# Macaron block: feed-forward, gated attention, feed-forward, with layer norms

A Trainium2 kernel in Tile, and a series of changes to it. Each change is traced through the code, then its result is given.

`Plan` records engine calls, derives predecessors from overlapping accesses to each tile, simulates five engines in `order`, and issues the calls by start time inside `tc.manual_schedule()`. For tiles that share a tag, `order` also makes each op in the new tile's `heads` follow all `users` of the tile whose slot it takes. Setup loads the weights through staging tiles on the sync and scalar queues and splits them into high and low parts, so that `mm3` forms each product from three matmuls on the PE. The loop over `NB` merges the attention of one batch with the feed-forward units of its neighbours, evacuating PSUM with scalar and vector work. Running maxima in `run` are tested at the end, and a slower path runs under `tc.If(redo > 0)`.

## The inputs

The reference program's inputs, by name, type and shape:

~~~text
L0_attn_x: float32 [32, 512, 256]
L0_attn_Wq: float32 [256, 256]
L0_attn_Wk: float32 [256, 256]
L0_attn_Wv: float32 [256, 256]
L0_attn_Wf: float32 [256, 256]
L0_attn_g_norm_w: float32 [64]
L0_attn_Wo: float32 [256, 256]
L0_ffn_m1: float32 [256, 64]
L0_ffn_m2: float32 [64, 16, 64]
L0_ffn_mb: float32 [16, 64]
L0_ffn_w1: float32 [256, 16, 64]
L0_ffn_w2: float32 [64, 16, 256]
L0_ffn_b2: float32 [256]
~~~

## The kernel

This version passes the check below. Parts that the changes do not touch are left out, as marked.

~~~python
from contextlib import ExitStack
import concourse.bass as bass
import concourse.tile as tile
from concourse import mybir
from concourse._compat import with_exitstack
F32 = mybir.dt.float32
F32R = mybir.dt.float32r
BF16 = mybir.dt.bfloat16
I32 = mybir.dt.int32
AF = mybir.ActivationFunctionType
ALU = mybir.AluOpType
AX = mybir.AxisListType
PSUM = bass.MemoryType.PSUM
P = 128
LN_EPS = 1e-5
NORM_EPS = 1e-5
ROUND = 1.5 * 2.0**14
ROUND2 = 1.5 * 2.0**24
BIG = 2.0**120
F_MAX = 2.0**36
E_MAX = 2.0**98
NLV = 7
SF = 0
SE = NLV + 1
NSLOT = NLV + 2
def _tables():
    import numpy as np
    i = np.arange(P)[:, None]
    t = np.arange(P)[None, :]
    cum = np.zeros((P, 4, P), np.float32)
    cum[:, 0] = i <= t
# ... lines 32 to 58 left out
def _late(ap, lv):
    names = "abc"[: len(ap.shape) - 1]
    outer = " ".join(names)
    h = 1 if lv == 0 else 1 << (lv - 1)
    v = ap.rearrange(f"{outer} (n u h) -> {outer} n u h", u=2, h=h)
    idx = tuple([slice(None)] * (len(names) + 1) + [0 if lv == 0 else 1])
    return v[idx]
class _Engine:
    def __init__(self, plan, name, real):
        self.plan, self.name, self.real = plan, name, real
    def __getattr__(self, method):
        def record(*args, **kw):
            self.plan.record(self.name, method, getattr(self.real, method), args, kw)
        return record
class Plan:
    LATENCY = 70.0
    DMA_LATENCY = 2000.0
    def __init__(self, nc):
        self.ops = []
        self.preds = []
        self.rank = []
        self.touched = {}
        self.users = {}
        self.heads = {}
        self.slots = {}
        self.at = None
        for name in ("tensor", "vector", "scalar", "gpsimd", "sync"):
            setattr(self, name, _Engine(self, name, getattr(nc, name)))
    @staticmethod
    def free_range(ap):
        dims = list(ap.ap)
        row = dims[0][0]
        first = ap.offset % row if row else ap.offset
        return first, first + sum(abs(s) * (n - 1) for s, n in dims[1:])
    @staticmethod
    def width(ap):
        n = 1
        for k in list(ap.shape)[1:]:
            n *= k
        return n
    def cost(self, engine, method, out, ins, kw, accum):
        if engine == "sync":
            return 60.0
        if method in ("memset", "preload_act_table_set"):
            return 200.0
        n = max(self.width(a) for a in [out, *ins] if a is not None)
        in_psum = any(a.space == PSUM for a in [out, *ins])
        ptrs = sum(self.width(a) == 1 for a in ins) + accum
# ... lines 107 to 124 left out
    def record(self, engine, method, call, args, kw):
        i = len(self.ops)
        is_ap = lambda a: isinstance(a, bass.AP)
        aps = [a for a in args if is_ap(a)] + [a for k, a in kw.items() if k != "out" and is_ap(a)]
        outs, ins = [], []
        if "out" in kw:
            outs.append(kw["out"])
            ins = aps
        elif aps:
            outs.append(aps[0])
            ins = aps[1:]
        accum = kw.get("accum_out")
        if accum is not None:
            outs.append(accum)
            ins = [a for a in ins if a is not accum]
        preds = set()
        for ap, writes in [(a, False) for a in ins] + [(a, True) for a in outs]:
            if ap.space not in (PSUM, bass.MemoryType.SB):
                continue
            t = ap.tensor.name
            lo, hi = (0, 1 << 30) if ap.space == PSUM else self.free_range(ap)
            if t not in self.touched:
                self.touched[t] = []
                self.users[t] = set()
                meta = ap.tensor
                self.heads[t] = []
                self.slots.setdefault((meta.tag, meta.tag_meta.bufs), []).append(t)
            n_preds = len(preds)
            kept = []
            for lo2, hi2, w2, j in self.touched[t]:
                if (writes or w2) and lo <= hi2 and lo2 <= hi:
                    preds.add(j)
                    if writes and lo <= lo2 and hi2 <= hi:
                        continue
                kept.append((lo2, hi2, w2, j))
            if len(preds) == n_preds:
                self.heads[t].append(i)
            kept.append((lo, hi, writes, i))
            self.touched[t] = kept
            self.users[t].add(i)
        preds.discard(i)
        dur = self.cost(engine, method, outs[0] if outs else None, ins, kw, accum is not None)
        self.ops.append((engine, call, args, kw, dur))
        self.preds.append(preds)
        self.rank.append(i)
    def order(self):
        import heapq
        n = len(self.ops)
        for (_, bufs), tiles in self.slots.items():
            for old, new in zip(tiles, tiles[bufs:]):
                for i in self.heads[new]:
                    self.preds[i] |= self.users[old] - {i}
        succ = [[] for _ in range(n)]
        left = [len(p) for p in self.preds]
        for i, p in enumerate(self.preds):
            for j in p:
                succ[j].append(i)
        names = ["tensor", "vector", "scalar", "gpsimd", "sync"]
        idx = {e: k for k, e in enumerate(names)}
        clock = [0.0] * len(names)
        avail = [[] for _ in names]
        future = [[] for _ in names]
        ready = [0.0] * n
        start = [0.0] * n
        for i in range(n):
            if not left[i]:
                heapq.heappush(future[idx[self.ops[i][0]]], (0.0, self.rank[i], i))
        done = 0
        while done < n:
            best, at = None, None
            for k in range(len(names)):
                if avail[k]:
                    s = clock[k]
                elif future[k]:
                    s = max(clock[k], future[k][0][0])
                else:
                    continue
                if at is None or s < at:
                    best, at = k, s
            if best is None:
                stuck = [i for i in range(n) if left[i]]
                raise ValueError(f"no order: {[self.ops[i][2][:1] for i in stuck[:3]]}")
            k = best
            while future[k] and future[k][0][0] <= at:
                _, r, i = heapq.heappop(future[k])
                heapq.heappush(avail[k], (r, i))
            _, i = heapq.heappop(avail[k])
            start[i] = at
            dur = self.ops[i][4]
            clock[k] = at + dur
            end = at + dur + (self.DMA_LATENCY if k == 4 else 0)
            for j in succ[i]:
                kj = idx[self.ops[j][0]]
                ready[j] = max(ready[j], end + (0.0 if kj == k and k != 4 else self.LATENCY))
                left[j] -= 1
                if not left[j]:
                    heapq.heappush(future[kj], (ready[j], self.rank[j], j))
            done += 1
        self.start = start
        return sorted(range(n), key=lambda i: (start[i], i))
    def issue(self, tc):
        with tc.manual_schedule():
            for i in self.order():
                _, call, args, kw, _ = self.ops[i]
                call(*args, **kw)
@with_exitstack
def macaron_kernel(
# ... lines 232 to 242 left out
    mb: bass.AP,
    w1: bass.AP,
    w2: bass.AP,
    b2: bass.AP,
    cum_d: bass.AP,
    causal_d: bass.AP,
    pick_d: bass.AP,
    ident_d: bass.AP,
    tri_d: bass.AP,
    am_d: bass.AP,
    out: bass.AP,
):
    nc = plan = Plan(tc.nc)
    NB, T, DM = x.shape
    H, DK = 4, 64
    NP = H // 2
    NCH = T // P
    KC = DM // P
    D1, D2 = mb.shape
    FF = D1 * D2
    NFC = FF // P
    DL = m1.shape[1]
    TU = 2 * P
    NU = T // TU
    G = 512 // D2
    def bc(ap, axis, n):
        a = ap.unsqueeze(axis)
        shape = list(a.shape)
        shape[axis] = n
        return a.to_broadcast(shape)
    cp = ctx.enter_context(tc.tile_pool(name="const", bufs=1))
    fast = ctx.enter_context(ExitStack())
    def pool(stack, name, bufs=1, psum=False):
        if psum:
            return stack.enter_context(tc.tile_pool(name=name, bufs=bufs, space=PSUM))
        return stack.enter_context(tc.tile_pool(name=name, bufs=bufs))
# ... lines 279 to 283 left out
    def load_x(b):
        t = sp.tile([P, NCH, DM], F32, tag="x", name=f"x_{b}", bufs=4)
        nc.sync.dma_start(out=t, in_=x[b].rearrange("(c p) d -> p c d", p=P))
        xs[b] = t
    def split(name, shape, src_load, tag, pool, bufs=1):
        st = pool.tile(shape, F32, tag=tag, name=f"st_{name}", bufs=bufs)
        src_load(st)
        hl = cp.tile([shape[0], 2] + shape[1:], F32R, tag=name, name=f"{name}_hl")
        nc.scalar.copy(hl[:, 0], st)
        nc.vector.tensor_sub(hl[:, 1], st, hl[:, 0])
        return hl
    ident = cp.tile([P, P], F32, tag="ident", name="ident")
    nc.sync.dma_start(out=ident, in_=ident_d)
    load_x(0)
    m1_hl = split(
        "m1", [P, KC, 2, DL],
        lambda st: [
            nc.sync.dma_start(out=st[:, :, u, :], in_=m1.rearrange("(kc p) l -> p kc l", p=P))
            for u in range(2)
        ], "xT", fp, 3,
    )
    m2_st = fp.tile([P, FF], F32, tag="hT", name="m2_st", bufs=2)
    for u in range(2):
        nc.sync.dma_start(out=m2_st[u * DL : (u + 1) * DL], in_=m2.rearrange("l a b -> l (a b)"))
    m2_a = cp.tile([P, FF], F32R, tag="m2a", name="m2_a")
    nc.scalar.copy(m2_a, m2_st)
    m2_b = cp.tile([DL + 2, FF], F32R, tag="m2b", name="m2_b")
    nc.vector.tensor_sub(m2_b[0:DL], m2_st[0:DL], m2_a[0:DL])
    mb_st = fp.tile([DL + 2, FF], F32, tag="hT", name="mb_st", bufs=2)
    mb_hi = fp.tile([DL + 2, FF], F32R, tag="eqT", name="mb_hi", bufs=3)
    for r in range(2):
        nc.sync.dma_start(
            out=mb_st[DL + r : DL + r + 1], in_=mb.rearrange("a b -> (a b)").unsqueeze(0)
        )
    rows = slice(DL, DL + 2)
    nc.scalar.copy(mb_hi[rows], mb_st[rows])
    sel = cp.tile([DL + 2, 1], F32, tag="sel", name="sel")
    nc.sync.dma_start(out=sel[rows], in_=ident_d[1:3, 2:3])
    nc.vector.scalar_tensor_tensor(
        m2_b[rows], mb_st[rows], sel[rows], mb_hi[rows], ALU.mult, ALU.subtract
    )
    sgn = cp.tile([DL + 2, 1], F32, tag="sgn", name="sgn")
    nc.vector.tensor_scalar(sgn[rows], sel[rows], 2.0, -1.0, ALU.mult, ALU.add)
    nc.vector.tensor_scalar(m2_b[rows], m2_b[rows], sgn[rows], None, ALU.mult)
    pick_f = kp.tile([P, P], F32, tag="aw", name="pick_f", bufs=5)
    nc.scalar.dma_start(out=pick_f, in_=pick_d)
    pick = cp.tile([P, P], BF16, tag="pick", name="pick")
    nc.vector.tensor_copy(pick, pick_f)
    w1_hl = split(
        "w1", [P, KC, FF],
        lambda st: nc.scalar.dma_start(out=st, in_=w1.rearrange("(kc p) a b -> p kc (a b)", p=P)),
        "hT", fp, 2,
    )
    w2_v = w2.rearrange("b (c u) m -> u b c m", u=2)
    w2_hl = split(
        "w2", [P, NFC, DM],
        lambda st: [
            nc.scalar.dma_start(out=st[u * D2 : (u + 1) * D2], in_=w2_v[u]) for u in range(2)
        ], "hT", fp, 2,
    )
    hb2 = cp.tile([P, DM], F32, tag="hb2", name="hb2")
    nc.scalar.dma_start(out=hb2, in_=b2.unsqueeze(0).to_broadcast([P, DM]))
    nc.vector.tensor_scalar_mul(hb2, hb2, 0.5)
    def proj(w):
        return lambda st: nc.sync.dma_start(out=st, in_=w.rearrange("(kc p) e -> p kc e", p=P))
    wq_hl = split("wq", [P, KC, DM], proj(wq), "qT", sp)
    wk_hl = split("wk", [P, KC, DM], proj(wk), "kT", sp)
    def load_vf(st):
        nc.sync.dma_start(out=st[:, :, 0:DM], in_=wv.rearrange("(kc p) e -> p kc e", p=P))
        nc.sync.dma_start(out=st[:, :, DM:], in_=wf.rearrange("(kc p) e -> p kc e", p=P))
    wvf_hl = split("wvf", [P, KC, 2 * DM], load_vf, "v", sp)
    gw = cp.tile([P, 1], F32, tag="gw", name="gw")
    for u in range(2):
        nc.sync.dma_start(out=gw[u * DK : (u + 1) * DK], in_=g_norm_w.unsqueeze(1))
    def load_wo(st):
        nc.sync.dma_start(out=st, in_=wo.rearrange("(kc p) e -> p kc e", p=P))
        nc.vector.tensor_scalar(st, st, gw, None, ALU.mult)
    wo_hl = split("wo", [P, KC, DM], load_wo, "ktok", sp)
    cum_st = sp.tile([P, 4, P], F32, tag="L", name="cum_st")
    nc.sync.dma_start(out=cum_st, in_=cum_d)
    cum = cp.tile([P, 4, P], F32R, tag="cum", name="cum")
    nc.scalar.copy(cum, cum_st)
    causal = cp.tile([P, P], F32, tag="causal", name="causal")
    nc.sync.dma_start(out=causal, in_=causal_d)
    one = cp.tile([P, 1], F32, tag="one", name="one")
    nc.gpsimd.memset(one, 1.0)
    eighth = cp.tile([P, 2], F32, tag="eighth", name="eighth")
# ... lines 371 to 373 left out
    run = cp.tile([P, 8], F32, tag="run", name="run")
    nc.gpsimd.memset(run, 0.0)
    eqs, lr2s = [], []
    for n in range(2):
        t = cp.tile([P, D1, D2], BF16, tag=f"eq{n}", name=f"eq{n}")
        nc.gpsimd.memset(t.rearrange("p g d -> p (g d)"), 1.0)
        eqs.append(t)
        t = cp.tile([DL + 2, TU], F32R, tag=f"lr2{n}", name=f"lr2{n}")
        nc.gpsimd.memset(t.bitcast(F32), 1.0)
        lr2s.append(t)
    st = ps_s.tile([P, 2, NP, 2, DK], F32, tag="st", name="st")
    nc.vector.memset(st.rearrange("p i a u m -> p (i a u m)"), 0.0)
    def inv_sqrt(pool, var, n, scale, eps, name):
        v = pool.tile([P, n], F32, tag="rs_v", name=f"rsv_{name}", bufs=2)
        nc.vector.tensor_scalar(v, var, scale, eps, ALU.mult, ALU.add)
        return newton(pool, v, n, name)
    def newton(pool, v, n, name):
        y = pool.tile([P, n], F32, tag="rs_y", name=f"rsy_{name}", bufs=2)
        a = pool.tile([P, n], F32, tag="rs_a", name=f"rsa_{name}", bufs=2)
        nc.scalar.activation(y, v, AF.Ln)
        nc.scalar.activation(y, y, AF.Exp, scale=-0.5)
        nc.vector.tensor_mul(a, y, y)
        nc.vector.scalar_tensor_tensor(a, a, -0.5, v, ALU.mult, ALU.mult)
        nc.vector.scalar_tensor_tensor(y, a, 1.5, y, ALU.add, ALU.mult)
        return y
    def norm(xt, pool, name):
        st = pool.tile([P, NCH, 6], F32, tag="ln_st", name=f"st_{name}", bufs=2)
        mv = pool.tile([P, NCH, 2], F32, tag="ln_mv", name=f"mv_{name}", bufs=2)
        for c in range(NCH):
            nc.vector.bn_stats(st[:, c, :], xt[:, c, :])
            nc.vector.bn_aggr(mv[:, c, :], st[:, c, :])
        return mv, inv_sqrt(pool, mv[:, :, 1], NCH, 1.0, LN_EPS, name)
    def norm_transposed(xt, mv, rstd, c0, hi, lo, psum, tag, name):
        pt = psum.tile([P, KC, 2, P], F32, tag=tag, name=f"pxT_{name}")
        for n in range(2):
            c = c0 + n
            xn = kp.tile([P, DM], F32, tag="xn", name=f"xn_{name}_{c}", bufs=2)
            nc.vector.tensor_scalar(
                xn, xt[:, c, :], mv[:, c, 0:1], rstd[:, c : c + 1], ALU.subtract, ALU.mult
            )
            for kc in range(KC):
                nc.tensor.transpose(pt[:, kc, n, :], xn[:, kc * P : (kc + 1) * P], ident)
        ptv = pt.rearrange("p k n t -> p k (n t)")
        nc.scalar.copy(hi, ptv)
        nc.vector.tensor_sub(lo, ptv, hi)
    def mm3(o, ws, xs_, first=True, last=True, **kw):
        n = len(ws)
        for i in range(n):
            (wh, wl), (xh, xl) = ws[i], xs_[i]
            for j, (a, b_) in enumerate(((wh, xh), (wh, xl), (wl, xh))):
                nc.tensor.matmul(
                    o, a, b_, start=(first and i == 0 and j == 0),
                    stop=(last and i == n - 1 and j == 2), **kw,
                )
    n_eq, n_lr = [0], [0]
    def ffn_a(unit):
        xt, name, u, lnorm = unit["x"], unit["name"], unit["u"], unit["norm"]
        if u == 0:
            lnorm.append(norm(xt, fp, name))
            yield 0
        mv, rstd = lnorm[0]
        c0 = u * 2
        nm = f"{name}_{u}"
        xT = fp.tile([P, 2, KC, TU], F32R, tag="xT", name=f"xT_{nm}", bufs=3)
# ... lines 438 to 441 left out
        pl = ps_m.tile([P, TU], F32, tag="ps", name=f"pl_{nm}")
        mm3(
            pl, [(m1_hl[:, 0, kc].rearrange("p u l -> p (u l)"),
                  m1_hl[:, 1, kc].rearrange("p u l -> p (u l)")) for kc in range(KC)],
            [(xT[:, 0, kc], xT[:, 1, kc]) for kc in range(KC)],
        )
        lr = fp.tile([P, TU], F32R, tag="lr", name=f"lr_{nm}", bufs=2)
# ... lines 449 to 454 left out
        eqT = fp.tile([P, NFC, TU], BF16, tag="eqT", name=f"eqT_{nm}", bufs=3)
        unit["eqT"] = eqT
        for n in range(2):
            eq = eqs[n_eq[0] % 2]
            n_eq[0] += 1
            for hf in range(FF // 512):
                pm = ps_m.tile([P, G, D2], F32, tag="ps", name=f"pm_{nm}_{n}_{hf}")
# ... lines 462 to 466 left out
                mx = fp.tile([P, G], F32, tag="mx", name=f"mx_{nm}_{n}_{hf}", bufs=2)
# ... lines 468 to 472 left out
                yield 432
            nc.sync.dma_start_transpose(
                out=eqT[:, :, n * P : (n + 1) * P], in_=eq.rearrange("p g d -> p (g d)")
            )
    def ffn_w1(unit):
        xT, eqT = unit["xT"], unit["eqT"]
        nm = f"{unit['name']}_{unit['u']}"
        hT = fp.tile([P, 2, NFC, TU], F32R, tag="hT", name=f"hT_{nm}", bufs=2)
        unit["hT"] = hT
        for f2 in range(0, NFC, 2):
            pd = ps_f.tile([P, 2, TU], F32, tag="ps", name=f"pd_{nm}_{f2}")
            for i in range(2):
# ... lines 485 to 487 left out
                mm3(
                    pd[:, i, :],
                    [(w1_hl[:, 0, kc, fcols], w1_hl[:, 1, kc, fcols]) for kc in range(KC)],
                    [(xT[:, 0, kc], xT[:, 1, kc]) for kc in range(KC)], first=False,
                )
            hi, lo = hT[:, 0, f2 : f2 + 2, :], hT[:, 1, f2 : f2 + 2, :]
# ... lines 494 to 496 left out
    def ffn_w2(unit):
        xt, hT, c0 = unit["x"], unit["hT"], unit["u"] * 2
        nm = f"{unit['name']}_{unit['u']}"
        po = ps_f.tile([P, 2, DM], F32, tag="ps", name=f"po_{nm}")
# ... lines 501 to 510 left out
        if unit["last"]:
            b = unit["b"]
            nc.sync.dma_start(
                out=out[b].rearrange("(c p) d -> p c d", p=P)[:, c0 : c0 + 2, :],
                in_=xt[:, c0 : c0 + 2, :],
            )
    def project_out(xt, o, rs, name):
        o_v = o.rearrange("p c (h e) -> p (c h) e", e=DK)
        oT = sp.tile([P, 2, KC, T], F32R, tag="X", name=f"oT_{name}")
        for u in range(NU):
            hs = slice(u * 2 * H, (u + 1) * 2 * H)
            nc.vector.tensor_tensor(o_v[:, hs], o_v[:, hs], bc(rs[:, hs], 2, DK), ALU.mult)
            pt = ps_a.tile([P, KC, 2, P], F32, tag="ps", name=f"poT_{name}_{u}")
            for n in range(2):
                for kc in range(KC):
                    nc.tensor.transpose(
                        pt[:, kc, n, :], o[:, 2 * u + n, kc * P : (kc + 1) * P], ident
                    )
            ptv = pt.rearrange("p k n t -> p k (n t)")
# ... lines 530 to 533 left out
        for u in range(NU):
            py = ps_a.tile([P, 2, DM], F32, tag="ps", name=f"py_{name}_{u}")
            for n in range(2):
                tok = slice((2 * u + n) * P, (2 * u + n + 1) * P)
                mm3(
                    py[:, n, :], [(oT[:, 0, kc, tok], oT[:, 1, kc, tok]) for kc in range(KC)],
                    [(wo_hl[:, 0, kc], wo_hl[:, 1, kc]) for kc in range(KC)],
                )
            nc.vector.tensor_add(
# ... lines 543 to 545 left out
    def attention(b):
# ... lines 547 to 549 left out
        X = sp.tile([P, 2, KC, T], F32R, tag="X", name=f"X_{b}")
# ... lines 551 to 556 left out
        kT = sp.tile([P, NP, T], F32, tag="kT", name=f"kT_{b}")
        qT = sp.tile([P, NP, T], F32, tag="qT", name=f"qT_{b}")
        v = sp.tile([P, NCH, DM], F32, tag="v", name=f"v_{b}")
        L = sp.tile([P, NCH, DM], F32, tag="L", name=f"L_{b}")
        sums = sp.tile([P, 8], F32, tag="sums", name=f"sums_{b}", bufs=2)
        n_sum = NCH
        def project(w_hl, is_q, pr):
            cols = slice(pr * P, (pr + 1) * P)
            pp = ps_a.tile([P, T], F32, tag="ps", name=f"pqk_{b}_{pr}_{is_q}")
            mm3(
                pp, [(w_hl[:, 0, kc, cols], w_hl[:, 1, kc, cols]) for kc in range(KC)],
                [(X[:, 0, kc], X[:, 1, kc]) for kc in range(KC)],
            )
            sg = sp.tile([P, T], F32, tag="sg", name=f"sg_{b}_{pr}_{is_q}", bufs=1)
# ... lines 571 to 579 left out
        for c in range(NCH):
            pvf = ps_a.tile([P, 2 * DM], F32, tag="ps", name=f"pvf_{b}_{c}")
            tok = slice(c * P, (c + 1) * P)
            mm3(
                pvf, [(X[:, 0, kc, tok], X[:, 1, kc, tok]) for kc in range(KC)],
                [(wvf_hl[:, 0, kc], wvf_hl[:, 1, kc]) for kc in range(KC)],
            )
            nc.scalar.activation(
# ... lines 588 to 598 left out
        Lhl = sp.tile([P, 2, NCH, DM], F32R, tag="X", name=f"Lhl_{b}")
# ... lines 600 to 607 left out
        ktok = sp.tile([P, NCH, DM], F32, tag="ktok", name=f"ktok_{b}")
        for c2 in range(0, NCH, 2):
            pk = ps_a.tile([P, 2, DM], F32, tag="ps", name=f"pk_{b}_{c2}")
# ... lines 611 to 618 left out
        ep = sp.tile([P, NCH, DM], F32, tag="ep", name=f"ep_{b}")
        sd = sp.tile([P, NCH, DM], F32, tag="sd", name=f"sd_{b}")
# ... lines 621 to 623 left out
        ):
            pc = ps_a.tile([P, 2, DM], F32, tag="ps", name=f"pc_{b}_{len(terms[0])}")
            for i in range(2):
                n = 2 * len(terms[i])
                for j in range(n):
                    m, c = terms[i][j // 2]
# ... lines 630 to 633 left out
            hl = sp.tile([P, 2, 2, DM], F32, tag="t1", name=f"hl_{b}_{len(terms[0])}")
# ... lines 635 to 637 left out
            for d, sign in ((e, -0.125), (g, 0.125)):
                t = sp.tile([P, 2, DM], F32, tag="sg", name=f"el_{b}_{len(terms[0])}_{sign}")
# ... lines 640 to 646 left out
            nc.vector.tensor_mul(g, g, s[:, blocks])
            yield 440 if blocks is inner else 900
        nc.vector.tensor_max(run, run, sums)
        o = sp.tile([P, NCH, DM], F32, tag="t1", name=f"o_{b}")
        lsum = sp.tile([P, NCH, H], F32, tag="lsum", name=f"lsum_{b}", bufs=2)
        sts = [None]
        for c in range(NCH - 1):
            for h in range(H):
# ... lines 655 to 657 left out
                for i, (w_, m_) in enumerate(((ktok, sd), (sd, v))):
                    nc.tensor.matmul(
                        st[r, i, pr, u, :], w_[:, c, hc], m_[:, c, hc],
                        start=(c == 0 and pr == 0 and i == 0), stop=True, skip_group_check=True,
                    )
            t = kp.tile([P, 2, NP, P], F32, tag="sts", name=f"sts_{b}_{c}", bufs=2)
            nc.scalar.copy(t, st.rearrange("p i a u m -> p i a (u m)"))
            sts.append(t)
            yield 640
        def block(c):
# ... lines 668 to 684 left out
            def token_pairs(k_, q_, name):
                res = []
                for u in range(2):
                    r = slice(u * DK, (u + 1) * DK)
                    pp = ps_a.tile([P, NP, P], F32, tag="ps", name=f"p{name}_{nm}_{u}")
# ... lines 690 to 693 left out
                    m = kp.tile([P, NP, P], F32, tag="aw", name=f"{name}_{nm}_{u}", bufs=5)
                    nc.vector.tensor_tensor(m, pp, bc(causal, 1, NP), ALU.mult)
                    res.append(m)
                return res
            a = token_pairs(kT[:, :, tok], qT[:, :, tok], "a")
            psd = ps_a.tile([P, NP, P], F32, tag="ps", name=f"psd_{nm}")
            for pr in range(NP):
                nc.tensor.transpose(psd[:, pr, :], sd[:, c, pr * P : (pr + 1) * P], ident)
            sdT = kp.tile([P, NP, P], F32, tag="sdT", name=f"sdT_{nm}", bufs=2)
            nc.scalar.copy(sdT, psd)
            yield 1090
            px = ps_a.tile([P, DM], F32, tag="ps", name=f"px_{nm}")
            by_pairs(px, a, sd, qT[:, :, tok], 0)
            p = kp.tile([P, H, DK], F32, tag="p", name=f"p_{nm}", bufs=2)
            pf = p.rearrange("p h m -> p (h m)")
            nc.vector.tensor_mul(pf, px, ep[:, c, :])
            nmx = kp.tile([P, H], F32, tag="nmx", name=f"nmx_{nm}", bufs=2)
# ... lines 711 to 718 left out
            ppT = ps_a.tile([P, NP, P], F32, tag="ps", name=f"ppT_{nm}")
            for pr in range(NP):
                nc.tensor.transpose(ppT[:, pr, :], pf[:, pr * P : (pr + 1) * P], ident)
            pT = kp.tile([P, NP, P], F32, tag="pT", name=f"pT_{nm}", bufs=2)
# ... lines 723 to 726 left out
            po = ps_a.tile([P, DM], F32, tag="ps", name=f"poa_{nm}")
# ... lines 728 to 730 left out
        live = [block(c) for c in range(NCH)]
        order = [live[0]]
        nxt = 1
        while order:
            for g in list(order):
                r_ = next(g, None)
                if r_ is None:
                    order.remove(g)
                else:
                    yield r_
                if nxt < NCH and len(order) < 2:
                    order.append(live[nxt])
                    nxt += 1
        sq = sp.tile([P, NCH, DM], F32, tag="ep", name=f"sq_{b}")
        nc.gpsimd.tensor_mul(sq, o, o)
        ss = sp.tile([P, NCH * H], F32, tag="ss", name=f"ss_{b}", bufs=2)
# ... lines 747 to 750 left out
        l2 = sp.tile([P, NCH * H], F32, tag="l2", name=f"l2_{b}", bufs=2)
        nc.vector.scalar_tensor_tensor(l2, lf, NORM_EPS * DK, lf, ALU.mult, ALU.mult)
        nc.vector.tensor_add(ss, ss, l2)
        nc.vector.tensor_scalar(ss, ss, 1.0 / DK, None, ALU.mult)
        rs = newton(sp, ss, NCH * H, f"o{b}")
        yield from project_out(xt, o, rs, f"{b}")
    def attention_any(xt):
        mv, rstd = norm(xt, sp, "any")
        X = sp.tile([P, 2, KC, T], F32R, tag="X", name="X")
# ... lines 760 to 764 left out
        kT = sp.tile([P, NP, T], F32, tag="kT", name="kT")
        for pr in range(NP):
            cols = slice(pr * P, (pr + 1) * P)
            for w_hl in (wq_hl, wk_hl):
                pp = ps_a.tile([P, 512], F32, tag="ps", name="pqk")
                mm3(
                    pp, [(w_hl[:, 0, kc, cols], w_hl[:, 1, kc, cols]) for kc in range(KC)],
                    [(X[:, 0, kc], X[:, 1, kc]) for kc in range(KC)],
                )
                sg = sp.tile([P, T], F32, tag="sg", name="sg")
                nc.scalar.activation(sg, pp, AF.Exp, scale=-1.0)
                nc.vector.tensor_scalar_add(sg, sg, 1.0)
                nc.vector.reciprocal(sg, sg)
                if w_hl is wk_hl:
                    nc.vector.tensor_mul(kT[:, pr, :], pp, sg)
                    continue
# ... lines 781 to 787 left out
        v = sp.tile([P, NCH, DM], F32, tag="v", name="v")
        g8 = sp.tile([P, NCH, DM], F32, tag="g8", name="g8")
        s = sp.tile([P, NCH, DM], F32, tag="s", name="s")
        for c in range(NCH):
            pvf = ps_a.tile([P, 512], F32, tag="ps", name="pvf")
            tok = slice(c * P, (c + 1) * P)
            mm3(
                pvf, [(X[:, 0, kc, tok], X[:, 1, kc, tok]) for kc in range(KC)],
                [(wvf_hl[:, 0, kc], wvf_hl[:, 1, kc]) for kc in range(KC)],
            )
            nc.scalar.copy(v[:, c, :], pvf[:, 0:DM])
# ... lines 799 to 805 left out
        sT = sp.tile([P, NP, T], F32, tag="sT", name=f"sT", bufs=1)
        k = sp.tile([P, NCH, DM], F32, tag="k", name=f"k", bufs=1)
        for pr in range(NP):
            pt = ps_a.tile([P, 512], F32, tag="ps", name=f"psT_{pr}")
# ... lines 810 to 814 left out
        for c2 in range(0, NCH - 1, 2):
            pk = ps_a.tile([P, 2, DM], F32, tag="ps", name=f"pk_{c2}")
# ... lines 817 to 823 left out
        o = sp.tile([P, NCH, DM], F32, tag="o", name=f"o", bufs=1)
        hk = hv = None
        for c in range(NCH):
            tok = slice(c * P, (c + 1) * P)
            first_c, last_c = c == 0, c == NCH - 1
            nm = c
            d = kp.tile([P, NSLOT * DM + P], F32, tag="d", name=f"d_{nm}", bufs=1)
            for s0 in range(0, NSLOT, 2):
                pd = ps_a.tile([P, 512], F32, tag="ps", name=f"pdl_{nm}_{s0}")
# ... lines 833 to 852 left out
            dT = kp.tile([P, NP, NLV + 1, P], F32, tag="dT", name=f"dT_{nm}", bufs=1)
            for pr in range(NP):
                for hf in range(2):
                    pd = ps_a.tile([P, 512], F32, tag="ps", name=f"pdT_{nm}_{pr}_{hf}")
# ... lines 857 to 865 left out
            sd = kp.tile([P, NLV + 1, DM], F32, tag="sd", name=f"sd_{nm}", bufs=1)
            nc.gpsimd.tensor_mul(sd, dd[:, 0 : NLV + 1, :], bc(s[:, c, :], 1, NLV + 1))
            sdT = kp.tile([P, NP, NLV, P], F32, tag="sdT", name=f"sdT_{nm}", bufs=1)
            nc.gpsimd.tensor_mul(sdT, dT[:, :, 0:NLV, :], bc(sT[:, :, tok], 2, NLV))
            pa = ps_a.tile([P, H, P], F32, tag="ps", name=f"pa_{nm}")
# ... lines 871 to 875 left out
            for l0 in range(0, NLV + 1, 2):
                a = kp.tile([P, 2, H, P], F32, tag="a", name=f"a_{nm}_{l0}", bufs=2)
# ... lines 878 to 880 left out
                px = ps_a.tile([P, 2, DM], F32, tag="ps", name=f"px_{nm}_{l0}")
# ... lines 882 to 910 left out
            p = kp.tile([P, H, DK], F32, tag="p", name=f"p_{nm}", bufs=2)
            pf = p.rearrange("p h m -> p (h m)")
            nc.gpsimd.tensor_add(pf, dd[:, 1, :], dd[:, 2, :])
            mx = kp.tile([P, H], F32, tag="amx", name=f"amx_{nm}", bufs=2)
# ... lines 915 to 917 left out
            sm = kp.tile([P, H], F32, tag="asm", name=f"asm_{nm}", bufs=2)
# ... lines 919 to 921 left out
            ppT = ps_a.tile([P, NP, P], F32, tag="ps", name=f"ppT_{nm}")
            for pr in range(NP):
                nc.tensor.transpose(ppT[:, pr, :], pf[:, pr * P : (pr + 1) * P], ident)
            pT = kp.tile([P, NP, P], F32, tag="pT", name=f"pT_{nm}", bufs=1)
            nc.scalar.copy(pT, ppT)
            end = kp.tile([P, NP], F32, tag="end", name=f"end_{nm}", bufs=2)
# ... lines 928 to 930 left out
            for l0 in range(0, NLV + 1, 4):
                pw = ps_r.tile([P, H, 4, P // 2], F32, tag="pw", name=f"pw_{nm}_{l0}")
# ... lines 933 to 950 left out
            po = ps_a.tile([P, DM], F32, tag="ps", name=f"poa_{nm}")
# ... lines 952 to 964 left out
            if not last_c:
                pu = ps_a.tile([P, 4, DK], F32, tag="ps", name=f"pu_{nm}")
# ... lines 967 to 975 left out
                hk_n = kp.tile([P, NP, DK], F32, tag="hk", name=f"hk_{nm}", bufs=2)
                hv_n = hv_bd[c % len(hv_bd)]
                if first_c:
                    nc.vector.tensor_copy(hk_n, pu[:, 0:2, :])
# ... lines 980 to 993 left out
        ss = sp.tile([P, NCH * H], F32, tag="ss", name="ss")
        sq = sp.tile([P, NCH, DM], F32, tag="s", name="sq")
# ... lines 996 to 1001 left out
    def units(name, b, last):
        lnorm = []
        return [
            {"x": xs[b], "b": b, "name": f"{name}{b}", "u": u, "norm": lnorm, "last": last}
            for u in range(NU)
        ]
    def chain(*gens):
        for g in gens:
            yield from g
    def merge(*streams):
        live = [[0.0, total, g] for total, g in streams if total]
        while live:
            s_ = min(live, key=lambda z: z[0] / z[1])
            r_ = next(s_[2], None)
            if r_ is None:
                live.remove(s_)
            else:
                s_[0] += r_ + 1.0
    A_COST = 440 + 650 + 4 * 432
    B_COST = 4 * 1530 + 2 * 2620
    ATT_COST = 36000
    pend = []
    def ffn_b(unit):
        g1 = ffn_w1(unit)
        g2 = ffn_w2(pend.pop(0)) if pend else iter(())
        for i in range(4):
            yield next(g1)
            if i % 2 == 1:
                r_ = next(g2, None)
                if r_ is not None:
                    yield r_
        for r_ in chain(g1, g2):
            yield r_
        pend.append(unit)
    def flush_b():
        while pend:
            yield from ffn_w2(pend.pop(0))
    def run_a(us):
        for u in us:
            yield from ffn_a(u)
    def run_b(us, flush):
        for u in us:
            yield from ffn_b(u)
        if flush:
            yield from flush_b()
    def ffn_stream(parts):
        for ub, ua in parts:
            live = []
            if ub:
                live.append([0.0, B_COST * len(ub), run_b(ub, False)])
            if ua:
                live.append([0.0, A_COST * len(ua), run_a(ua)])
            while live:
                s_ = min(live, key=lambda z: z[0] / z[1])
                r_ = next(s_[2], None)
                if r_ is None:
                    live.remove(s_)
                else:
# ... lines 1060 to 1072 left out
    for b in range(NB):
        parts = []
        n = 0
        gu = units("g", b - 1, True) if b > 0 else None
        if b + 2 < NB:
            load_x(b + 2)
            fu[b + 2] = units("f", b + 2, False)
        parts.append((fu.get(b + 1), gu))
        parts.append((gu, fu.get(b + 2)))
        cost = sum(B_COST * len(u or ()) + A_COST * len(a or ()) for u, a in parts)
        merge((ATT_COST, attention(b)), (cost, ffn_stream(parts)))
        if pend and not pend[0]["last"]:
# ... lines 1085 to 1093 left out
    over = sp.tile([P, 8], F32, tag="sums", name="over", bufs=2)
    nc.vector.tensor_scalar(over[:, 0:NCH], run[:, 0:NCH], F_MAX, None, ALU.is_gt)
    nc.vector.tensor_scalar(over[:, NCH:], run[:, NCH:], E_MAX, None, ALU.is_gt)
    any_ = cp.tile([P, 1], F32, tag="any", name="any_")
    nc.vector.tensor_reduce(any_, over, AX.X, ALU.add)
    pn = ps_a.tile([1, 1], F32, tag="ps", name="pn")
    nc.tensor.matmul(pn, any_, one, start=True, stop=True)
    again = cp.tile([1, 1], I32, tag="again", name="again")
# ... lines 1102 to 1108 left out
    with tc.If(redo > 0), ExitStack() as slow:
        rp = pool(slow, "redo")
        tri = rp.tile([P, NSLOT, P], F32, tag="tri", name="tri")
        nc.sync.dma_start(out=tri, in_=tri_d)
        am = rp.tile([P, NLV + 1, P], F32, tag="am", name="am")
        nc.sync.dma_start(out=am, in_=am_d)
        ones = rp.tile([P, DK], F32, tag="ones", name="ones")
        nc.gpsimd.memset(ones, 1.0)
        q_bd = rp.tile([P, NP, NCH, 2, P], F32, tag="qbd", name="q_bd")
        nc.gpsimd.memset(q_bd.rearrange("p a c u t -> p (a c u t)"), 0.0)
        p_at, hv_bd = [], []
        for n in range(2):
            t = rp.tile([P, H, P], F32, tag=f"pat{n}", name=f"p_at{n}")
            nc.gpsimd.memset(t.rearrange("p h t -> p (h t)"), 0.0)
            p_at.append(t)
        for n in range(3):
            t = rp.tile([P, NP, P], F32, tag=f"hvbd{n}", name=f"hv_bd{n}")
            nc.gpsimd.memset(t.rearrange("p h t -> p (h t)"), 0.0)
            hv_bd.append(t)
        with tc.For_i(0, NB) as b:
            xt = rp.tile([P, NCH, DM], F32, tag="x", name="x_any")
            def rows_of(ap):
                return ap[bass.ds(b, 1)].rearrange("o (c p) d -> p (o c) d", p=P)
            nc.sync.dma_start(out=xt, in_=rows_of(x))
            def ffn_any(name):
                nonlocal fp, kp, ps_m, ps_f
                lnorm = []
                with ExitStack() as stack:
                    fp, kp = pool(stack, f"{name}_f"), pool(stack, f"{name}_k")
                    ps_m, ps_f = (pool(stack, f"{name}_{i}", 2, True) for i in "mf")
                    for u in range(NU):
                        unit = {"x": xt, "name": name, "u": u, "norm": lnorm, "last": False}
                        for g in (ffn_a(unit), ffn_w1(unit), ffn_w2(unit)):
                            for _ in g:
                                pass
# ... lines 1144 to 1150 left out
_INS = [
# ... lines 1152 to 1154 left out
def kernel(**inputs):
# ... lines 1156 to 1161 left out
    for name, a in named:
# ... lines 1163 to 1165 left out
        args.append(nc.dram_tensor(f"in_{name}_dram", a.shape, dt, kind="ExternalInput").ap())
    shape = arrays["in_L0_attn_x_dram"].shape
    args.append(nc.dram_tensor("out_0_dram", shape, F32, kind="ExternalOutput").ap())
# ... lines 1169 to 1173 left out
~~~

## The check

Each version is built for the chip and then run in the instruction-level simulator with its race detector on. The run must end, and the outputs must be finite and agree with the reference within bounds. A version can fail by a data race (a PSUM bank conflict among them), a semaphore race, a deadlock, NaN or inf, wrong values, a read of memory that it has not written, or a refusal by the build. The simulator fills memory that was never written with NaN and refuses most reads of bytes that still belong to an earlier tile. Tile gives a tile its slot at its first write; tiles of one tag take their slots in the order in which the code first writes them, while other ready work may be reordered; a deadlock over slots is found when the kernel is built.

## Change 1, to the kernel above

~~~diff
--- before.py
+++ after.py
@@ -157,8 +157,6 @@
                     if writes and lo <= lo2 and hi2 <= hi:
                         continue
                 kept.append((lo2, hi2, w2, j))
-            if len(preds) == n_preds:
-                self.heads[t].append(i)
             kept.append((lo, hi, writes, i))
             self.touched[t] = kept
             self.users[t].add(i)
~~~

The change removes the lines in `record` that append an operation to `self.heads[t]`, so these lists stay empty when `order` walks `self.slots`. Two things are to be checked: whether the sequence from `order` puts every first write to a tile after the last use of the tile whose slot it takes, and whether the edges left in `preds` order all accesses to tiles sharing a tag.

With the append gone, `self.heads[t] = []` stays empty, so `for i in self.heads[new]:` adds nothing. Tag "hT" has `bufs=2`, and its first three tiles are `m2_st`, `mb_st` and `st_w1`. The first load of each is ready at 0.0. By the printed loads, sync dispatches half of `m2_st` at 180 and `mb_st`'s first row at 240. Of the printed scalar calls ready at 0.0, only `pick_f`'s 128-element load is ahead of the `st_w1` load. If it is modelled under 240, `m2_st` and `st_w1` take both slots, and `mb_st` is first written while neither has been read out; if not, `st_w1` waits on scalar ahead of the copies that the releases of `m2_st` and `mb_st` need.

The remaining edges come from `self.touched[t]`, kept per tile, so none joins two tiles of a tag. Inside `m2_st` the second half has the same free range as the first and waits for it: 180 + 60 + 2000 + 70 = 2310.

In the first case `mb_st`'s load at 240 therefore blocks sync ahead of that second half. `nc.scalar.copy(m2_a, m2_st)` needs the second half, and `m2_st` is held at least until that copy. `st_w1`'s `tensor_sub` stands on the vector engine behind the `sgn` op, which needs `sel`, loaded on sync behind `mb_st`'s load. Neither slot is released, and the build deadlocks.

Verdict: it deadlocks.

Result: the version deadlocked.

~~~text
DeadlockException: Deadlock detected!
Tile mb_st_86 (needed by I-7075, InstDMACopy from kernel.py::227) is waiting for a slot of tag 'hT' of pool 'ffn' (bufs=2); all of that tag's slots are held by m2_st_83, st_w1_92.
If the tiles on a line above must be live at the same time, raise bufs= for their tag or give some of them another tag.
  line 1167, in kernel: with tile.TileContext(nc) as tc:
~~~

## Change 2, to the kernel above

~~~diff
--- before.py
+++ after.py
@@ -79,7 +79,6 @@
         self.rank = []
         self.touched = {}
         self.users = {}
-        self.heads = {}
         self.slots = {}
         self.at = None
         for name in ("tensor", "vector", "scalar", "gpsimd", "sync"):
@@ -147,9 +146,11 @@
                 self.touched[t] = []
                 self.users[t] = set()
                 meta = ap.tensor
-                self.heads[t] = []
-                self.slots.setdefault((meta.tag, meta.tag_meta.bufs), []).append(t)
-            n_preds = len(preds)
+                fifo = self.slots.setdefault(meta.tag, [])
+                n = meta.tag_meta.bufs
+                if len(fifo) >= n:
+                    preds |= self.users[fifo[len(fifo) - n]]
+                fifo.append(t)
             kept = []
             for lo2, hi2, w2, j in self.touched[t]:
                 if (writes or w2) and lo <= hi2 and lo2 <= hi:
@@ -157,8 +158,6 @@
                     if writes and lo <= lo2 and hi2 <= hi:
                         continue
                 kept.append((lo2, hi2, w2, j))
-            if len(preds) == n_preds:
-                self.heads[t].append(i)
             kept.append((lo, hi, writes, i))
             self.touched[t] = kept
             self.users[t].add(i)
@@ -170,10 +169,6 @@
     def order(self):
         import heapq
         n = len(self.ops)
-        for (_, bufs), tiles in self.slots.items():
-            for old, new in zip(tiles, tiles[bufs:]):
-                for i in self.heads[new]:
-                    self.preds[i] |= self.users[old] - {i}
         succ = [[] for _ in range(n)]
         left = [len(p) for p in self.preds]
         for i, p in enumerate(self.preds):
~~~

The change drops `heads` and the slot loop in `order`, and has `record` give a tile's first recorded operation the users of the tile `bufs` places earlier under its tag. Two things are to be checked: whether `users` of the older tile is complete at that moment, and whether every operation that can come first on the new tile is ordered after those users.

`preds |= self.users[fifo[len(fifo) - n]]` copies the set as it stands at the new tile's first recorded op. `ffn_w1` on f1's units reads `unit["xT"]`, which belongs to `ffn_a`, and `ffn_stream` reaches f2's `run_a` one part later. The readers of f1's `mv`, and of f0's before it, are recorded by then, so the copied set lacks nothing here.

`norm` fills `mv` with one `bn_aggr` per chunk, on disjoint free ranges. Only chunk 0's call is first recorded and gets the slot edges. Chunk 1's call follows just its own `bn_stats`, which follows just the load of `x_2`, a tag with `bufs=4`.

f0's `tensor_scalar` reads of `mv[:, c, 0:1]` wait for `Ln` and `Exp` on scalar and for PE transposes that free the two "xn" slots. `order` hands the idle vector engine f2's ready `bn_aggr` first. Both "ln_mv" slots belong to f0 and f1. `issue` makes the calls by start time inside `tc.manual_schedule()`, so the reads that would free f0's slot stand behind the `bn_aggr` waiting for it. The build deadlocks.

Verdict: it deadlocks.

Result: the version deadlocked.

~~~text
DeadlockException: Deadlock detected!
Tile mv_f2_288 (needed by I-7142, InstBNStatsAggregate from kernel.py::224) is waiting for a slot of tag 'ln_mv' of pool 'ffn' (bufs=2); all of that tag's slots are held by mv_f0_119, mv_f1_156.
If the tiles on a line above must be live at the same time, raise bufs= for their tag or give some of them another tag.
  line 1164, in kernel: with tile.TileContext(nc) as tc:
~~~

## Change 3, to the kernel above

~~~diff
--- before.py
+++ after.py
@@ -170,10 +170,6 @@
     def order(self):
         import heapq
         n = len(self.ops)
-        for (_, bufs), tiles in self.slots.items():
-            for old, new in zip(tiles, tiles[bufs:]):
-                for i in self.heads[new]:
-                    self.preds[i] |= self.users[old] - {i}
         succ = [[] for _ in range(n)]
         left = [len(p) for p in self.preds]
         for i, p in enumerate(self.preds):
~~~

The change deletes the loop in `order` that adds the users of an older tile to the predecessors of the `heads` of the tile taking its slot. Two things are to be checked: whether tiles of one tag are still first written in an order their `bufs` slots can serve, and whether no engine's issued sequence holds a slot's new writer ahead of an operation its release needs.

`record` still fills `heads` and `users`, but no line reads them once the loop is gone. `preds` then holds only overlaps inside one tile. Under tag "hT", with two slots, the plan first writes `m2_st`, `mb_st` and `st_w1`, and every one of those first loads is ready at 0.0. Sync runs `ident`, `x_0`, half of `m1` and half of `m2_st`, each 60.0, before `mb_st`'s first row at 240. Of the printed calls ready at 0.0, scalar has a single 128-element load ahead of `st_w1`'s. Three tiles are thus opened before `m2_st` has a reader, one more than the slots can serve.

On sync, `m2_st[u * DL : (u + 1) * DL]` spans the whole free range for both `u`. `free_range` ignores partitions, so the second load waits for the first to land, until 2310 in the model. It is queued behind `mb_st`'s load.

If the 128-element load is modelled under 240, `m2_st` and `st_w1` hold the slots and `mb_st`'s load waits for a release; if not, `st_w1`'s load waits on scalar ahead of the copies that the releases of `m2_st` and `mb_st` need. `m2_st` needs its second half, its copy into `m2_a` and a `tensor_sub`, while `st_w1` needs a `tensor_sub` that stands on the vector engine behind the `sgn` op, whose `sel` load is queued on sync behind `mb_st`'s load. In the first case the second half cannot pass the blocked load; either way the circle closes in a deadlock.

Verdict: it deadlocks.

Result: the version deadlocked.

~~~text
DeadlockException: Deadlock detected!
Tile mb_st_86 (needed by I-7075, InstDMACopy from kernel.py::225) is waiting for a slot of tag 'hT' of pool 'ffn' (bufs=2); all of that tag's slots are held by m2_st_83, st_w1_92.
If the tiles on a line above must be live at the same time, raise bufs= for their tag or give some of them another tag.
  line 1165, in kernel: with tile.TileContext(nc) as tc:
~~~

## Change 4, to the kernel above

~~~diff
--- before.py
+++ after.py
@@ -326,12 +326,12 @@
     nc.vector.tensor_scalar(sgn[rows], sel[rows], 2.0, -1.0, ALU.mult, ALU.add)
     nc.vector.tensor_scalar(m2_b[rows], m2_b[rows], sgn[rows], None, ALU.mult)
     pick_f = kp.tile([P, P], F32, tag="aw", name="pick_f", bufs=5)
-    nc.scalar.dma_start(out=pick_f, in_=pick_d)
+    nc.sync.dma_start(out=pick_f, in_=pick_d)
     pick = cp.tile([P, P], BF16, tag="pick", name="pick")
     nc.vector.tensor_copy(pick, pick_f)
     w1_hl = split(
         "w1", [P, KC, FF],
-        lambda st: nc.scalar.dma_start(out=st, in_=w1.rearrange("(kc p) a b -> p kc (a b)", p=P)),
+        lambda st: nc.sync.dma_start(out=st, in_=w1.rearrange("(kc p) a b -> p kc (a b)", p=P)),
         "hT", fp, 2,
     )
     w2_v = w2.rearrange("b (c u) m -> u b c m", u=2)
~~~

The change issues the loads of `pick_f` and of the `w1` staging tile from `nc.sync` instead of `nc.scalar`. Two things are to be checked: whether the `w1` load, waiting on the sync queue for an `hT` slot, holds back no load that the release of `m2_st` or `mb_st` needs, and whether the readers of `pick_f` and the staging tile still wait for their loads.

`st_w1` is the third "hT" tile with `bufs=2`, so the loop in `order` gives its load all `users` of `m2_st`: two loads, `nc.scalar.copy(m2_a, m2_st)` and the `tensor_sub` into `m2_b[0:DL]`. By the printed loads `m2_st`'s second half is dispatched no earlier than 180 + 60 + 2070 = 2310, so its copy is ready at 4440 or later and the `w1` load later still. `mb_st`'s rows go out around 240 and 2370, and `sel` is ready at 0.0. All these sync loads precede the `w1` load. Each op starts after its predecessors end, so every slot wait points to an earlier call and nothing needed for a release is held back.

`pick_f` is the first tile printed under "aw", with five slots, so its load waits for no slot. `record` treats `out=` alike for every engine: `nc.vector.tensor_copy(pick, pick_f)` and both reads of `st` in `split` overlap the load and take it as predecessor. The Trainium skill's "DMA: Bandwidth & Descriptors" has SP and ACT loads run on the same 16 engines, complete only at the full increment. Tile places that wait from the accesses, so readers find landed data.

Verdict: it passes the check.

Result: the version passed the check.

## Change 5, to the kernel above

~~~diff
--- before.py
+++ after.py
@@ -79,7 +79,6 @@
         self.rank = []
         self.touched = {}
         self.users = {}
-        self.heads = {}
         self.slots = {}
         self.at = None
         for name in ("tensor", "vector", "scalar", "gpsimd", "sync"):
@@ -147,9 +146,11 @@
                 self.touched[t] = []
                 self.users[t] = set()
                 meta = ap.tensor
-                self.heads[t] = []
-                self.slots.setdefault((meta.tag, meta.tag_meta.bufs), []).append(t)
-            n_preds = len(preds)
+                fifo = self.slots.setdefault(meta.tag, [])
+                n = meta.tag_meta.bufs
+                if len(fifo) >= n:
+                    preds |= self.users[fifo[len(fifo) - n]]
+                fifo.append(t)
             kept = []
             for lo2, hi2, w2, j in self.touched[t]:
                 if (writes or w2) and lo <= hi2 and lo2 <= hi:
@@ -157,8 +158,6 @@
                     if writes and lo <= lo2 and hi2 <= hi:
                         continue
                 kept.append((lo2, hi2, w2, j))
-            if len(preds) == n_preds:
-                self.heads[t].append(i)
             kept.append((lo, hi, writes, i))
             self.touched[t] = kept
             self.users[t].add(i)
@@ -170,10 +169,6 @@
     def order(self):
         import heapq
         n = len(self.ops)
-        for (_, bufs), tiles in self.slots.items():
-            for old, new in zip(tiles, tiles[bufs:]):
-                for i in self.heads[new]:
-                    self.preds[i] |= self.users[old] - {i}
         succ = [[] for _ in range(n)]
         left = [len(p) for p in self.preds]
         for i, p in enumerate(self.preds):
@@ -201,9 +196,6 @@
                     continue
                 if at is None or s < at:
                     best, at = k, s
-            if best is None:
-                stuck = [i for i in range(n) if left[i]]
-                raise ValueError(f"no order: {[self.ops[i][2][:1] for i in stuck[:3]]}")
             k = best
             while future[k] and future[k][0][0] <= at:
                 _, r, i = heapq.heappop(future[k])
~~~

The change replaces `heads` and the slot loop in `order` with predecessors that `record` adds at a tile's first recorded operation, and deletes the `best is None` error. Two things are to be checked: whether `preds` is acyclic so that `best` is always set while `done < n`, and whether every possible first write of a tile follows all users of the tile whose slot it takes.

Entries in `self.touched[t]` and members of `self.users` are indices of ops already being recorded, and `preds.discard(i)` removes the op itself. Every edge therefore runs from a lower index to a higher one. While `done < n`, the lowest unfinished index has `left` equal to 0 and sits in some `avail` or `future`, so `best` is set and the deleted error cannot be reached with these edges.

The slot edges go to one op per tile, the first recorded. `norm` writes `mv[:, c, :]` chunk by chunk: chunk 0 is elements 0 to 1, chunk 1 is 2 to 3, and `lo <= hi2` asks 2 <= 1. Chunk 1's `bn_aggr` on f2's tile thus has no edge to chunk 0's and none to older tiles. It follows its `bn_stats`, which follows the load of `x_2`.

That load waits for no slot. While f0's `tensor_scalar` reads of `mv` await `newton`'s scalar steps and the transposes freeing "xn", `order` fills the vector engine with this `bn_aggr`. f0 and f1 hold both "ln_mv" slots. The `bn_aggr` needs f0's, but f0's remaining reads are vector ops issued behind it. Neither can proceed: a deadlock over slots.

Verdict: it deadlocks.

Result: the version deadlocked.

~~~text
DeadlockException: Deadlock detected!
Tile mv_f2_288 (needed by I-7142, InstBNStatsAggregate from kernel.py::221) is waiting for a slot of tag 'ln_mv' of pool 'ffn' (bufs=2); all of that tag's slots are held by mv_f0_119, mv_f1_156.
If the tiles on a line above must be live at the same time, raise bufs= for their tag or give some of them another tag.
  line 1161, in kernel: with tile.TileContext(nc) as tc:
~~~
